# A change to a kernel

A Trainium2 kernel in raw Bass. Each change is traced through the code before it is run; then its result is given, and at the end why.

## The inputs

From the reference program:

~~~python
kernel_name = 'mk_xattn_ffn_d1_seqx_r8_f5a9f1'
~~~

The reference program's inputs, by name, type and shape:

~~~text
x: float32 [16, 256, 128]
ctx_1024: float32 [16, 64, 128]
L0_xattn_Wk: float32 [128, 128]
L0_xattn_Wv: float32 [128, 128]
L0_xattn_bv: float32 [128]
L0_xattn_Wq: float32 [128, 128]
L0_xattn_bq: float32 [128]
L0_xattn_Wo: float32 [128, 128]
L0_xattn_bo: float32 [128]
L0_ffn_Wr: float32 [128, 8]
L0_ffn_br: float32 [8]
L0_ffn_W1: float32 [8, 128, 512]
L0_ffn_b1: float32 [8, 512]
L0_ffn_g1: float32 [8, 512]
L0_ffn_be1: float32 [8, 512]
L0_ffn_W2: float32 [8, 512, 128]
L0_ffn_b2: float32 [8, 128]
L0_ffn_g2: float32 [8, 128]
L0_ffn_be2: float32 [8, 128]
~~~

## The kernel

This version passes the check below. Parts that the changes do not touch are left out, as marked.

~~~python
import concourse.bass as bass
import numpy as np
from concourse import mybir
from contextlib import ExitStack
F32, F16, BF16, U32, I32 = (mybir.dt.float32, mybir.dt.float16, mybir.dt.bfloat16, mybir.dt.uint32,
                            mybir.dt.int32)
ALU = mybir.AluOpType
ACT = mybir.ActivationFunctionType
AX = mybir.AxisListType
class Count:
    def __init__(self, sem):
        self.sem, self.n = sem, 0
# ... lines 13 to 15 left out
def build(nc, A, out):
    P = 128
    B, S, D = A["x"].shape
    KEYS = A["ctx_1024"].shape[1]
    TOKENS = B * S
    TILES = TOKENS // P
    E, _, F = A["L0_ffn_W1"].shape
    K = 2
# ... lines 24 to 30 left out
    SLOT_TILES = K * TOKENS // P + E - 1
# ... lines 32 to 34 left out
    PACKS = -(-SLOT_TILES // PACK)
# ... lines 36 to 48 left out
    with ctx:
# ... lines 50 to 178 left out
        row_tab = sb("row_tab", [1, SLOT_TILES], U32)
# ... lines 180 to 222 left out
        LAG1, LAG2 = 2, 4
        def sd1(j):
            return sd[(j + LAG1) % 4][:, 0:1]
        def rs1(j):
            return rs[(j + LAG1) % 4][:, 0:1]
        def sd2(j):
            return sd[(j + LAG2) % 4][:, 1:2]
        def rs2(j):
            return rs[(j + LAG2) % 4][:, 1:2]
        def rooted(p):
            return p - LAG1 + 1
# ... lines 234 to 243 left out
        def offset_bank(g):
            if g < 2:
                return psX[g]
            return psH[(SLOT_TILES - 5 + g) % 3] if g < 5 else psY[(SLOT_TILES - 8 + g) % 3]
# ... lines 248 to 313 left out
        p_h, s_rh, s_rl, p_y, s_hsum, s_s2, s_vv, s_std1, s_u, s_ur, s_st2, s_ag2, s_std2, s_w, \
            s_rs, s_z = (signal(n) for n in (
# ... lines 316 to 350 left out
        def sync(eng):
# ... lines 352 to 421 left out
            def answers_back(g):
                done = min(group_done(g), SLOT_TILES)
# ... lines 424 to 429 left out
            for g in range(GROUPS - 2):
                back_at[min(max(max(back_at, default=0) + 3, group_done(g) + NX + 2), SLOT_TILES - 1)] = g
            for j in range(NX, SLOT_TILES):
# ... lines 433 to 453 left out
        def gpsimd(eng):
# ... lines 455 to 533 left out
            def answer(j):
                eng.wait_ge(s_z, j + 1)
                if j + NZ >= SLOT_TILES:
# ... lines 537 to 563 left out
            for p in range(SLOT_TILES + 4):
                if 0 <= p - 4 < SLOT_TILES:
                    answer(p - 4)
                if p + LEAD < SLOT_TILES:
# ... lines 568 to 571 left out
        def tensor(eng):
# ... lines 573 to 883 left out
            def offset_sums(g):
# ... lines 885 to 887 left out
                elif 2 <= g < 5:
                    eng.wait_ge(s_rl, SLOT_TILES - 4 + g)
                elif g >= 5:
                    eng.wait_ge(s_u, SLOT_TILES - 7 + g)
# ... lines 892 to 910 left out
            for p in range(SLOT_TILES):
                down_hi(p)
                if p + 2 < SLOT_TILES:
                    addresses(p + 2)
                down_lo(p)
                if p + 2 < SLOT_TILES:
# ... lines 917 to 924 left out
        def scalar(eng):
# ... lines 926 to 1053 left out
            root1_guess(1)
            key_bias(1)
            for n in range(1, GROUPS + 1):
                if n <= 2:
                    root2_guess(n - 1)
                if n < GROUPS:
                    probs(n)
                if n > 2:
                    root2_guess(n - 1)
                if n == 7:
                    w_up(7)
                    w_down(0)
                if n == 8:
                    w_up_low(1)
                    w_up_low(2)
                if n == 1:
                    keys(1)
                if n in (3, 6):
                    values(n // 3)
                if n == 6:
                    w_rows_copy(1)
                if n < GROUPS - 1:
                    xT_copy(n + 1)
                if 2 < n < GROUPS:
                    pT_copy(n)
                xt_(n - 1)
                if n == 2:
                    pT_copy(2)
                pay_hi(n - 1)
                gate_exp(n - 1)
                if n == 1:
                    pT_copy(1)
                if n < GROUPS:
                    x2_copy(n)
                if n == 1:
                    sd_rows(1)
                if n == 4:
                    w_rows_copy(0)
                if n == 2:
                    eng.wait_ge(ld_w2[0], 16)
                    eng.wait_ge(ld_w2[1], 16)
                for c in DOWN_SQUARES.get(n, ()):
                    square_sum(1, w2_flat, w1h, c)
                if n == min(UP_SQUARES):
                    eng.wait_ge(ld_b1, 16)
                    eng.wait_ge(s_w1x, E)
                for c in UP_SQUARES.get(n, ()):
                    square_sum(0, w1f[:, :], w1l, c)
                if n == min(UP_HI):
                    eng.wait_ge(s_scale, 1)
                    scaled_ident()
                if n == 7:
                    w_up_low(0)
                    c2_scaled()
                for e_ in UP_HI.get(n, ()):
                    w_up(e_)
                for e_ in DOWN_HI.get(n, ()):
                    w_down(e_)
            def share_copy():
                eng.wait_ge(p_share, 1)
                eng.wait_ge(s_zero, 16 * (E + 1))
                copy(partsT, psX[0][0:2 * GT * E, :]).then_inc(s_shareT, 1)
            def relu1(j):
                eng.wait_ge(p_h, j + 1)
                eng.activation(rh_all(j), psH[j % 3][:, :].rearrange("p (c n) -> p c n", c=FC), ACT.Relu
                               ).then_inc(s_rh, 1)
            def sum_(j):
                eng.wait_ge(p_y, j + 1)
                eng.activation(square_mask[j % 2][:, P:P + 1], psY[j % 3][:, D + P:D + P + 1], ACT.Copy, scale=-1.0 / F
                               ).then_inc(s_hsum, 1)
            def std1(j):
                eng.wait_ge(s_s2, j + 1)
                eng.activation(vv[j % 4][:, :], s2[j % 4][:, :], ACT.Relu).then_inc(s_vv, 1)
                eng.wait_ge(s_vv, j + 1)
                eng.activation(sd1(j), vv[j % 4][:, :], ACT.Sqrt, bias=epsS[:, 0:1], scale=1.0 / F
                               ).then_inc(s_std1, 1)
            def relu2(j):
                eng.wait_ge(s_u, j + 1)
                eng.activation(ur[j % 3], u[j % 3], ACT.Relu).then_inc(s_ur, 1)
            def std2(j):
# ... lines 1134 to 1140 stand in the diff
            def scaled(j):
                eng.wait_ge(s_rg, j + 1)
                eng.activation(z[j % NW], w_[j % 3], ACT.Copy, scale=rg[j % 4][:, :]).then_inc(s_z, 1)
            w_down_low(0)
            w_down(4)
            w_down_low(1)
            w_down(5)
            w_down(6)
            w_down(7)
            w_down_low(2)
            w_down_low(3)
            relu1(0)
            relu1(1)
            eng.activation(y1[:, 0:1], ones[:, 0:1], ACT.Sqrt)
            for p in range(SLOT_TILES + LAG2):
                if 0 < p and p + 1 < SLOT_TILES:
                    relu1(p + 1)
                if 0 <= p - 1 < SLOT_TILES:
# ... lines 1159 to 1172 stand in the diff
                eng.wait_ge(s_res, g + 1)
                eng.dma_start(out_v[:, 2 * g:2 * g + 2, :, :], pairs(ya[g][1])).then_inc(s_out, 16)
        @block.vector
        def vector(eng):
            stat, root1, root2, smx, sums, tops, poss, scl, tabs, gat = (Count(q) for q in (
                q_stat, q_root1, q_root2, q_max, q_sum, q_top, q_pos, q_scale, q_tab, q_gate))
            def wkq_centred():
                wkq_ = Count(q_wkq)
                from_pe(eng, "wr_mean")
                eng.scalar_tensor_tensor(out=ident_wr[:, D:], in0=bank[6][:, 256:256 + E], scalar=-1.0 / D, in1=wr[:, :],
                                         op0=ALU.mult, op1=ALU.add).then_inc(c_wrc, 1)
                from_pe(eng, "wkq")
                wkq_.up(eng.bn_stats(wkq_st[:, :], bank[0][:, 0:D]))
                eng.wait_ge(wkq_.sem, wkq_.n)
                wkq_.up(eng.bn_aggr(wkq_mv[:, :], wkq_st[:, :]))
                eng.wait_ge(wkq_.sem, wkq_.n)
                eng.tensor_scalar(wkq[:, :], bank[0][:, 0:D], wkq_mv[:, 0:1], SCALE, ALU.subtract, ALU.mult
                                  ).then_inc(c_wkq, 1)
            def stats1(g):
                eng.wait_ge(ld_x[g], 16)
                for i in range(GT):
                    n = g * GT + i
                    t = eng.bn_stats(st1a[:, n, :], x[:, n, :])
                stat.up(t)
            def newton(k, v, y_, yy, vyy, z, r):
                a = y_ if k < 3 else z
                if k % 3 == 0:
                    return eng.tensor_tensor(yy, a, a, ALU.mult)
                if k % 3 == 1:
                    return eng.scalar_tensor_tensor(out=vyy, in0=yy, scalar=-0.5, in1=v, op0=ALU.mult, op1=ALU.mult)
                return eng.scalar_tensor_tensor(out=z if k == 2 else r, in0=vyy, scalar=1.5, in1=a, op0=ALU.add,
                                                op1=ALU.mult)
            def var1_(n):
                tiles = slice(0, FIRST) if n == 0 else slice(FIRST, TILES)
                eng.wait_ge(q_stat, stat.n)
                eng.tensor_tensor(apart[:, tiles], st1a[:, tiles, 1], st1a[:, tiles, 4], ALU.subtract)
                stat.up(eng.scalar_tensor_tensor(out=within[:, tiles], in0=st1a[:, tiles, 2], scalar=D * EPS,
                                                 in1=st1a[:, tiles, 5], op0=ALU.add, op1=ALU.add))
                eng.wait_ge(q_stat, stat.n)
                stat.up(eng.scalar_tensor_tensor(out=apart2[:, tiles], in0=apart[:, tiles], scalar=0.25,
                                                 in1=apart[:, tiles], op0=ALU.mult, op1=ALU.mult))
                eng.wait_ge(q_stat, stat.n)
                eng.scalar_tensor_tensor(out=ve1[:, tiles], in0=within[:, tiles], scalar=1.0 / D, in1=apart2[:, tiles],
                                         op0=ALU.mult, op1=ALU.add).then_inc(s_var1, 1)
            def root1_(n):
                tiles = slice(0, FIRST) if n == 0 else slice(FIRST, TILES)
                v, y_, yy, vyy, z, r = (t[:, tiles] for t in (ve1, y1, yy1, vyy1, z1, rstd1))
                for k in range(6):
                    if k == 0:
                        eng.wait_ge(s_guess1, n + 1)
                    else:
                        eng.wait_ge(q_root1, root1.n)
                    root1.up(newton(k, v, y_, yy, vyy, z, r))
                eng.wait_ge(q_root1, root1.n)
                eng.tensor_tensor(dev1[:, tiles], v, r, ALU.mult).then_inc(s_sd, 1)
                root1.up(eng.tensor_scalar(nrstd1[:, tiles], r, -1.0, None, ALU.mult))
            def max_(g):
                maxima(g)
                max_scaled(g)
            def maxima(g):
                eng.wait_ge(p_score, g + 1)
                if g >= 1:
                    eng.wait_ge(s_prob, g)
                smx.up(eng.tensor_reduce(smax[:, :], bank[1][:, 0:GT * KEYS].rearrange("p (i k) -> p i k", i=GT),
                                         AX.X, ALU.max))
            def max_scaled(g):
                eng.wait_ge(q_max, smx.n)
                eng.wait_ge(q_root1, 7 if g * GT < FIRST else 14)
                eng.tensor_tensor(nmax[:, :], smax[:, :], nrstd1[:, g * GT:(g + 1) * GT], ALU.mult).then_inc(s_smax, 1)
            def normed(g):
                eng.wait_ge(s_prob, g + 1)
                sums.up(eng.reciprocal(rsum[:, :], psum_[:, :]))
                if g >= 1:
                    eng.wait_ge(p_pT, g)
                eng.wait_ge(q_sum, sums.n)
                eng.tensor_tensor(prob[:, :, :], ex[:, :, :], per_key(rsum[:, :]), ALU.mult).then_inc(s_norm, 1)
            def stats2(g, scores=None):
                if scores is not None:
                    maxima(scores)
                eng.wait_ge(s_x2, g + 1)
# ... lines 1253 to 1408 left out
            def words(n):
                first, last = ((0, WHOLE), (WHOLE, SLOT_TILES))[n]
# ... lines 1411 to 1586 left out
            def affine(j):
                eng.wait_ge(s_rs, rooted(j + LAG1))
# ... lines 1589 to 1596 left out
            def gained(j):
                eng.wait_ge(s_ag2, j + 1)
                if j + LAG2 - 1 >= SLOT_TILES:
# ... lines 1600 to 1602 left out
            def roots(p):
                if p - LAG1 < SLOT_TILES:
                    eng.wait_ge(s_std1, p - LAG1 + 1)
                else:
                    eng.wait_ge(s_std2, p - LAG2 + 1)
                eng.reciprocal(rs[p % 4][:, :], sd[p % 4][:, :]).then_inc(s_rs, 1)
            for p in range(SLOT_TILES + LAG2):
                if p < SLOT_TILES:
# ... lines 1611 to 1617 left out
                if 0 <= p - 2 < SLOT_TILES:
                    columns(p - 2)
                if p >= LAG1:
                    roots(p)
                if 0 <= p - 3 < SLOT_TILES:
                    aggr2(p - 3)
                if 0 <= p - 2 < SLOT_TILES:
                    affine(p - 2)
                if 0 <= p - 1 < SLOT_TILES:
                    square_sums(p - 1)
                if 0 <= p - 3 < SLOT_TILES:
                    gained(p - 3)
                if 0 <= p - 2 < SLOT_TILES:
# ... lines 1631 to 1690 left out
~~~

## The check

Each version is built for the chip and then run in the instruction-level simulator with its race detector on. The run must end, and the outputs must be finite and agree with the reference within bounds. A version can fail by a data race, a semaphore race, a deadlock, NaN or inf, wrong values, a read of memory that it has not written, or a refusal by the build. The simulator fills memory that was never written with NaN and refuses most reads of bytes that still belong to an earlier tile. The race detector takes semaphore waits and drains, with what follows from them, as order. Queue order serves between TensorE's matmuls and transposes, except in the row-tile case below; on another engine it does not order a compute instruction's write after an earlier compute instruction's read, whatever the distance. It also counts as data races, when nothing orders them, two engines on one PSUM bank and 32-partition quadrant, reads included; two matmuls from different row tiles of one tiling mode into one bank and quadrant; and two Pool instructions in which different Q7 cores both read or both write the same 16 partitions, the cores being counted from each operand's start partition. A wait on an engine's compute instruction covers its earlier compute instructions. Most reads of SBUF or PSUM bytes last written under another tensor's name are refused, padding included.

## Change 1, to the kernel above

~~~diff
--- before.py
+++ after.py
@@ -1134,7 +1134,8 @@
                 eng.wait_ge(s_ag2, j + 1)
                 eng.activation(sd2(j), mv2[j % 4][:, 1:2], ACT.Sqrt, bias=epsS[:, 1:2]).then_inc(s_std2, 1)
             def gate_share(j):
-                eng.wait_ge(s_rs, rooted(j + LAG2))
+                if j + LAG2 - LAG1 >= SLOT_TILES:
+                    eng.wait_ge(s_rs, rooted(j + LAG2))
                 eng.wait_ge(s_word[j % NS], 16 * (j // NS + 1))
                 eng.activation(rg[j % 4][:, :], rs2(j), ACT.Copy, scale=words_of[:, j % NW, 1:2].bitcast(F32)
                                ).then_inc(s_rg, 1)
@@ -1159,14 +1160,14 @@
                     sum_(p - 1)
                 if 0 <= p - 3 < SLOT_TILES:
                     std2(p - 3)
-                if 0 <= p - 4 < SLOT_TILES:
-                    gate_share(p - 4)
                 if 0 <= p - 2 < SLOT_TILES:
                     relu2(p - 2)
                 if 0 <= p - 4 < SLOT_TILES:
-                    scaled(p - 4)
+                    gate_share(p - 4)
                 if 0 <= p - 1 < SLOT_TILES:
                     std1(p - 1)
+                if 0 <= p - 4 < SLOT_TILES:
+                    scaled(p - 4)
                 if p == SHARE_AT + 1:
                     share_copy()
             for g in range(GROUPS - 1):
~~~

### Trace

1. Hunks. Hunk 1: `gate_share(j)` keeps `eng.wait_ge(s_rs, rooted(j + LAG2))` only when `j + LAG2 - LAG1 >= SLOT_TILES`. It touches s_rs, `rs2(j)`, `rg[j % 4]` and the word columns. Hunk 2: the ScalarE loop order after `std2(p - 3)` was gate_share(p-4), relu2(p-2), scaled(p-4), std1(p-1). It becomes relu2(p-2), gate_share(p-4), std1(p-1), scaled(p-4). It touches ur, rg, vv, sd, z, w_ and s_ur, s_rg, s_vv, s_std1, s_z. Shapes and operands stay the same. Let N = SLOT_TILES.

2. Does `rs2(j)` still have a producer wait? `rs2(j)` is `rs[(j + 4) % 4][:, 1:2]`, written by `roots(j + 4)`. The first roots call is at p=2, so s_rs after roots(p) is p-1, matching `rooted(p)`; the read needs s_rs >= j+3. In the new order, at p=j+4, `relu2(j + 2)` comes first and waits `s_u` >= j+3. The printed `affine(j)` opens with `eng.wait_ge(s_rs, rooted(j + LAG1))`, so affine(j+2) waits s_rs >= j+3. VectorE also issues roots(p) before affine(p-2). The line incrementing s_u is left out (1589 to 1596); relu2 reads u behind s_u, and affine is the printed consumer of the root, so the chain rests on affine producing u.

3. Trips. p=4: relu2(2) waits s_u >= 3, affine(2) had s_rs >= 3, which is roots(4); gate_share(0) reads rs[0], written by roots(4). p=11: relu2(9) waits s_u >= 10, affine(9) had s_rs >= 10 = rooted(11); gate_share(7) reads rs[3], written by roots(11). p=N+1: relu2(N-1) exists and j=N-3, so j+2 = N-1 and no explicit wait is made. p=N+2: j=N-2, relu2 is absent, j+2 = N, so the wait s_rs >= N+1 is made. p=N+3: j=N-1, wait s_rs >= N+2; the last roots is p=N+3, giving exactly N+2. The guard matches the range of relu2 without a gap.

4. Did the dropped wait also protect `w_[j % 3]`, which scaled(j) reads with only an s_rg wait? The body of gained is left out in part; by its place it runs at VectorE p=j+3. roots(j+4) and affine(j+2) both come later in that queue at p=j+4, and a wait on an engine's compute instruction covers its earlier compute instructions. The s_u wait therefore covers the same writer, and the tail keeps s_rs.

5. The reverse direction: can gained(j) overwrite `w_[j % 3]` while scaled(j-3) still reads it, now that scaled follows std1 in a trip? scaled(j-3) is at ScalarE p=j+1. Before gained(j), roots(j+3) waits s_std1 >= j+2, which is std1(j+1) at ScalarE p=j+2. That is one trip after scaled(j-3). For j=6: scaled(3) at p=7, std1(7) at p=8, gained(6) at p=9. In the tail, roots(j+3) takes s_std2 >= j, std2(j-1) at p=j+2, still later. The margin shrank but holds.

6. Reuse of rs: roots(j+8) rewrites the slot read by gate_share(j) at p=j+4. It waits s_std1 >= j+7, std1(j+6) at p=j+7; in the tail s_std2 >= j+5, std2(j+4) at p=j+7. Both follow the read. For sd, roots(p) reads both columns after std1(p-2), which still follows std2(p-4) in trip p-1.

7. Reuse inside ScalarE, where queue order does not serve for a write after a read. gate_share(j) rewrites rg[j%4], read by scaled(j-4) at p=j. In p=j+3 scaled(j-1) waits s_rg >= j, and gate_share(j-1) was issued after scaled(j-4). The vv self-wait `eng.wait_ge(s_vv, j + 1)` remains too.

8. relu2 now precedes the s_word wait. Its write of ur[j%3] replaces data of tile j-3, whose VectorE uses by loop order are at p=j at the latest; s_u from affine(j), at p=j+2, covers them. The word wait still stands ahead of scaled's write of z.

9. Could scaled waiting behind std1(j+3) close a cycle? std1(j+3) needs s_s2 >= j+4, square_sums(j+3), directly after affine(j+2) on VectorE, and affine(j+2) was already required by relu2(j+2) before scaled(j). sum_(j+3), also earlier in that trip, already required p_y of that tile. Pool's answer(j) waits s_z later, yet tile j+3's p_y was needed already. The waits inside square_sums are left out; nothing printed makes it depend on s_z.

10. Weighing: no certain fault appears. The riskiest access is gate_share's read of `rs2(j)` without its own wait, closed by relu2's `eng.wait_ge(s_u, j + 1)` together with affine's `eng.wait_ge(s_rs, rooted(j + LAG1))`. The remaining doubt is the unseen reuse of word slots. The forecast is a pass.

Verdict before the run: it passes the check (chance of passing: 93 in 100).

### Result

The version passed the check. It also gave the right result on a Trainium2 chip.

## Why change 1 passed

A near version failed with a data race:

~~~text
RaceCondition: Single-core race (core 0)
READ(rs_2) without proper synchronization with prior op WRITE(rs_2) which is DVE instruction #1043, but this READ is only synchronized with DVE instructions through #1041.
Prior Instruction I-12121 : DVE Reciprocal wait:S[std2]>=71 out=[dt.float32@rs_2_set:[[2, 128], [1, 2]]] in=[dt.float32@sd_2_set:[[2, 128], [1, 2]]]  update:S[rstd]++1
Current Instruction I-9534 : ACT Activation wait:S[words6]>=144 out=[dt.float32@rg_2_set:[[1, 128], [1, 1]]] in=[dt.float32@rs_2_set+1:[[2, 128], [1, 1]], 0, dt.float32@words_of_set+1:[[20, 128], [1, 1]], 0] func=ActivationFunctionType.Copy  update:S[gate_over_sd]++1
~~~

From that version to this one:

~~~diff
--- before.py
+++ after.py
@@ -1135,4 +1135,6 @@
                 eng.activation(sd2(j), mv2[j % 4][:, 1:2], ACT.Sqrt, bias=epsS[:, 1:2]).then_inc(s_std2, 1)
             def gate_share(j):
+                if j + LAG2 - LAG1 >= SLOT_TILES:
+                    eng.wait_ge(s_rs, rooted(j + LAG2))
                 eng.wait_ge(s_word[j % NS], 16 * (j // NS + 1))
                 eng.activation(rg[j % 4][:, :], rs2(j), ACT.Copy, scale=words_of[:, j % NW, 1:2].bitcast(F32)
~~~

The rule, from the check and the message, is that a ScalarE read of what VectorE wrote is ordered only by a wait or a drain, with what follows from them, reaching its writer. `gate_share(j)` reads `rs2(j)`, written by `roots(j + LAG2)`, so it needs s_rs at j+3.

While `relu2(j + 2)` exists, it is issued first and waits s_u at j+3. `affine` waits `rooted(j + LAG1)`, which is again j+3 for tile j+2. This assumes affine raises s_u, since that increment is not printed.

At the end there is no such tile, and the guarded `eng.wait_ge(s_rs, rooted(j + LAG2))` takes over.

The near version lacks that guard. Its message fits p = 74: the Reciprocal waits std2 at 71 = p - LAG2 + 1 and writes rs_2, and the Activation fills rg_2, so j = 70. That read is ordered only through #1041, while the write is #1043. The restored wait asks s_rs for 73, exactly the increment of `roots(74)`.

Tile 70 is likely the last: one tile earlier, `std2` of the following tile waits s_ag2. That is likely raised by `aggr2`, queued behind the needed `roots`.

Moving `scaled` behind `std1` keeps w_ safe. `roots(j + 3)` waits for std1(j+1), or for std2(j-1) at the last tile, both issued after scaled(j-3), before `gained(j)` runs. This takes `gained` as the writer of w_, a line that is not printed.

The trace in hindsight. The forecast was right. Steps 2 and 3 decided it: they matched the dropped wait to `relu2` through s_u and `affine`, then showed that the guard begins where `relu2` ends. Their last-trip count, N+2, agrees with the near run if N is 71: 73. Step 2 rested on the unprinted s_u increment, and said so; step 8 placed the VectorE uses of ur by loop order alone, and step 9 left the inside of `square_sums` open. The pass settles that the checker found no race or hang on word slots, ur or the reordered `scaled`. The chip run gave the right result, which alone does not prove the order.

To carry over. When a wait is dropped because an earlier call's wait implies it, check the final trips in which that earlier call is no longer issued, and that a remaining wait reaches the exact writer there.
